# A change to a kernel

A Trainium2 kernel in Tile. Each change is traced through the code before it is run; then its result is given, and at the end why.

## The inputs

From the reference program:

~~~python
kernel_name = 'mk_seq_postln_d1_jaxref_r4_d1c03f'
~~~

The reference program's inputs, by name, type and shape:

~~~text
L0_attn_hidden_state: float32 [2, 1024, 512]
L0_attn_Wq: float32 [512, 512]
L0_attn_bq: float32 [512]
L0_attn_Wk: float32 [512, 128]
L0_attn_bk: float32 [128]
L0_attn_Wv: float32 [512, 128]
L0_attn_bv: float32 [128]
L0_attn_Wo: float32 [512, 512]
L0_attn_bo: float32 [512]
L0_ffn_gate_w: float32 [32, 512]
L0_ffn_w_gate_up: float32 [32, 512, 704]
L0_ffn_w_down: float32 [32, 352, 512]
L0_ffn_ws_gate_up: float32 [512, 1408]
L0_ffn_ws_down: float32 [704, 512]
~~~

## The kernel

This version passes the check below. Parts that the changes do not touch are left out, as marked.

~~~python
from collections import defaultdict
from contextlib import ExitStack
import concourse.bass as bass
import concourse.tile as tile
from concourse import mybir
from concourse.bass import ds, ts
from concourse.masks import make_identity, make_upper_triangular
from concourse._compat import with_exitstack
F32 = mybir.dt.float32
F32R = mybir.dt.float32r
F16 = mybir.dt.float16
BF16 = mybir.dt.bfloat16
I32 = mybir.dt.int32
U32 = mybir.dt.uint32
AF = mybir.ActivationFunctionType
ALU = mybir.AluOpType
# ... lines 17 to 23 stand in the diff
NT = T // P
KC = D // P
NH, NG, HD = 32, 8, 16
TB = 512
NBLK, BT = T // TB, TB // P
E, K, C, I = 32, 6, 96, 352
GR, EG, TG = 8, 4, 3
SH = 2 * I
NSF = 6
SCALE = 16.0
# ... lines 34 to 40 stand in the diff
    const = ctx.enter_context(tc.tile_pool(name="const", bufs=1))
    mem = ctx.enter_context(tc.tile_pool(name="mem", bufs=1))
    sp = ctx.enter_context(tc.tile_pool(name="sp", bufs=3))
    dram = ctx.enter_context(tc.tile_pool(name="dram", bufs=1, space=DRAM))
    psum = ctx.enter_context(tc.tile_pool(name="psum", bufs=1, space=PSUM))
    def s4(shape, dtype, name):
# ... lines 47 to 53 stand in the diff
    def dtile(name, shape, dtype=F32):
        return dram.tile(shape, dtype, tag=name, name=name)
    x1_d = dtile("x1_d", [NROW, XW])
    acc_d = dtile("acc_d", [NROW, D])
    x1T_d = [dtile(f"x1T_d{k}", [P, KC, TB]) for k in range(NBLK)]
    qd = [[dtile(f"qd{k}_{c}", [3, P, TB], BF16) for c in range(KC)] for k in range(NBLK)]
    kd = [dtile(f"kd{b}", [3, P, S], BF16) for b in range(NB)]
    od = [dtile(f"od{i}", [P, TB]) for i in range(4)]
    rd = [dtile(f"rd{i}", [4, TB]) for i in range(4)]
    wsrc = a["wqkv"].rearrange("(c p) n -> p c n", p=P)
    xsrc = a["xT"].rearrange("(c p) t -> p c t", p=P)
    def fetch_pairs(name, src):
        tiles = []
        for h in range(2):
            st = s4([P, 2, 512], F32, f"{name}{h}")
            nc.sync.dma_start(out=st, in_=src[:, ts(h, 2), :])
            tiles.append(st)
# ... lines 71 to 79 stand in the diff
    nc.sync.dma_start(out=bo_sb, in_=a["bo"].broadcast_to([P, D]))
    gw_sb = fixed_tile("gw_sb", [P, KC, E])
    nc.sync.dma_start(out=gw_sb, in_=a["gwT"].rearrange("(c p) e -> p c e", p=P))
    ident = fixed_tile("ident", [P, P])
    make_identity(nc, ident)
    identb = fixed_tile("identb", [P, P], BF16)
    nc.vector.tensor_copy(identb, ident)
    estack = fixed_tile("estack", [P, E])
    nc.vector.tensor_reduce(estack, ident.rearrange("p (c e) -> p e c", e=E), AX.X, ALU.add)
    eps = fixed_tile("eps", [P, 1])
    nc.gpsimd.memset(eps, EPS)
    mhalf = fixed_tile("mhalf", [P, 1])
    nc.gpsimd.memset(mhalf, -0.5)
    V = []
    for b in range(NB):
        V.append([s4([P, 4, NG, 32], F32, f"v{b}_{h}") for h in range(2)])
        for h in range(2):
            nc.gpsimd.memset(V[b][h], 1.0)
    kpair = [s4([99, 2, S], BF16, f"kst{i}") for i in range(2)]
    for kp in kpair:
        nc.gpsimd.memset(kp[96:99, :, :], 1.0)
    def kst(u):
        return kpair[(u % 4) // 2][:, u % 2, :]
    def split(pair, src, how="av"):
        hi, lo = pair
        if how[0] == "a":
            nc.scalar.copy(hi, src)
        elif how[0] == "v":
            nc.vector.tensor_copy(hi, src)
        else:
            nc.gpsimd.tensor_scalar(hi, src, 1.0, 0.0, ALU.mult, ALU.add)
        (nc.vector if how[1] == "v" else nc.gpsimd).tensor_tensor(lo, src, hi.bitcast(F32), ALU.subtract)
    def pair(name, n=512, rows=P):
        t = (s4 if n > 256 else s2)([P, 2, n], F32R, name)
        return t[:rows, 0, :], t[:rows, 1, :]
    def products(ps, weights, data):
        n = len(weights)
        k = 0
        for (wh, wl), (dh, dl) in zip(weights, data):
            for l, r in ((wh, dh), (wl, dh), (wh, dl)):
                nc.tensor.matmul(ps, lhsT=l, rhs=r, start=(k == 0), stop=(k == 3 * n - 1))
                k += 1
                yield 1
    def cut(p, cols):
        return p[0][:, cols], p[1][:, cols]
    wkv = [pair(f"wkv{c}", 256) for c in range(KC)]
    wq = [pair(f"wq{c}") for c in range(KC)]
    xs = {}
    def split_x(k, how):
# ... lines 129 to 140 stand in the diff
        yield from products(ps, w, xs[k])
        bias = b_sb[:, m : m + 1]
        if m == 1:
            vT = s2([P, TB], F32, f"vT{k}")
            nc.scalar.activation(vT, ps, AF.Identity, bias=bias)
            yield -1
# ... lines 147 to 156 stand in the diff
        if fast:
            nc.scalar.activation(p3[:, 0, :], ps, AF.Identity, bias=bias)
            nc.vector.scalar_tensor_tensor(r, ps, bias, p3[:, 0, :], ALU.add, ALU.subtract)
        else:
            q = s2([P, TB], F32, f"q{k}_{m}")
            nc.scalar.activation(q, ps, AF.Identity, bias=bias)
            nc.gpsimd.tensor_scalar(p3[:, 0, :], q, 1.0, 0.0, ALU.mult, ALU.add)
            nc.gpsimd.tensor_tensor(r, q, p3[:, 0, :], ALU.subtract)
        nc.gpsimd.tensor_scalar(p3[:, 1, :], r, 1.0, 0.0, ALU.mult, ALU.add)
        nc.gpsimd.tensor_tensor(p3[:, 2, :], r, p3[:, 1, :], ALU.subtract)
        if not fast:
            yield -2
        dst = kd[k // 2][:, :, ts(k % 2, TB)] if m == 0 else qd[k][m - 2]
        nc.sync.dma_start(out=dst.rearrange("n p t -> p n t"), in_=p3)
    units = [(k, g) for k in range(NBLK) for g in range(NG)]
    NU = len(units)
    done = defaultdict(int)
    qst, maxima, o_ps, chunk, att, x1T, kept = {}, {}, {}, {}, {}, {}, {}
    def fetch_stacks(u):
        k, g = units[u]
        src = kd[k // 2][:, ds(g * HD, HD), :]
        for r0, n, p in ((0, 3, 0), (48, 2, 1), (80, 1, 2)):
            nc.sync.dma_start(
                out=kst(u)[r0 : r0 + n * HD, :], in_=src[p : p + 1].broadcast_to([n, HD, S])
            )
        q = s4([99, 4, TB], BF16, f"qst{u}")
        qst[u] = q
        src = qd[k][g // 2][:, ts(g % 2, 64), :]
        for r0, n in ((0, 3), (48, 2), (80, 1)):
            nc.sync.dma_start(
                out=q[r0 : r0 + n * HD, :, :].rearrange("r j t -> r (j t)"),
                in_=src[0:n].rearrange("n (d j) t -> n d (j t)", j=4),
            )
    def max_steps(u, i):
        if i == 0:
            maxima[u] = sp.tile([P, 4, BT, 2], F32, tag="mx", name=f"mx{u}")
        qt = i // 2
        for j in (2 * (i % 2), 2 * (i % 2) + 1):
            for h in range(2):
                ps = bank("mx", [P, 512], f"pm{u}_{i}_{j}_{h}")
                nc.tensor.matmul(
                    ps, lhsT=qst[u][0:96, j, ts(qt, P)], rhs=kst(u)[0:96, ts(h, 512)], start=True, stop=True
                )
                nc.vector.tensor_reduce(maxima[u][:, j, qt, h : h + 1], ps, AX.X, ALU.max)
                yield
    def max_place(u):
        neg = sp.tile([P, 16], F32, tag="neg", name=f"neg{u}")
        nc.vector.tensor_reduce(
            neg, maxima.pop(u).rearrange("p j q h -> p (j q) h"), AX.X, ALU.max, negate=True
        )
        n3 = sp.tile([P, 3, 16], BF16, tag="n3", name=f"n3_{u}")
        nc.gpsimd.tensor_scalar(n3[:, 0, :], neg, 1.0, 0.0, ALU.mult, ALU.add)
        r = sp.tile([P, 16], F32, tag="nr", name=f"nr{u}")
        nc.gpsimd.tensor_tensor(r, neg, n3[:, 0, :], ALU.subtract)
# ... lines 211 to 216 stand in the diff
        nc.scalar.copy(nT, pt)
        yield
        nc.sync.dma_start(out=qst[u][96:99, :, :].rearrange("n j (q t) -> n (j q) t", t=P), in_=nT)
    def scores(u, kt, j, es):
        ps = bank("sc", [P, 512], f"ps{u}_{kt}_{j}")
        nc.tensor.matmul(ps, lhsT=kst(u)[:, ts(kt, P)], rhs=qst[u][:, j, :], start=True, stop=True)
        if j % 2 == 0:
            es.append(s4([P, 2, 512], F32, f"e{u}_{kt}_{j}"))
        nc.scalar.activation(es[-1][:, j % 2, :], ps, AF.Exp, scale=1.0 / HD**0.5)
    def weigh(u, kt, es):
        k, g = units[u]
        if kt == 0:
            o_ps[u] = bank("o", [P, TB], f"po{u}")
        for j in range(4):
            nc.tensor.matmul(
                o_ps[u][32 * j : 32 * j + 32, :],
                lhsT=V[k // 2][kt // 4][:, kt % 4, g, :],
                rhs=es[j // 2][:, j % 2, :],
                start=(kt == 0),
                stop=(kt == 7),
            )
    def leave(u):
        k, g = units[u]
        c, s = g // 2, g % 2
        half = slice(64 * s, 64 * s + 64)
        o = s2([P, TB], F32, f"o{u}")
        nc.scalar.copy(o, o_ps.pop(u))
        yield
        o_d, r_d = od[u % 4], rd[u % 4]
        nc.sync.dma_start(out=o_d, in_=o)
        yield
        rows = o_d.rearrange("(j r) t -> j r t", r=32)
        den = sp.tile([P, 16], F32, tag="den", name=f"den{u}")
        nc.sync.dma_start(out=den, in_=rows[:, HD, :].rearrange("j (q t) -> j q t", t=16))
        if s == 0:
# ... lines 252 to 263 stand in the diff
            nc.gpsimd.tensor_tensor(t, un, rec, ALU.mult)
            split(att[k, c], t, "pp")
            del chunk[k, c]
# ... lines 267 to 308 stand in the diff
        while done["x1T", k] < BT:
            yield -1
        for h in range(2):
            nc.sync.dma_start(out=x1T_d[k][:, ts(h, 2), :], in_=x1T[k][h])
        ps = bank("m", [P, TB], f"pr{k}")
        for c in range(KC):
            nc.tensor.matmul(
                ps[32 * c : 32 * c + 32, :],
                lhsT=gw_sb[:, c, :],
                rhs=x1T[k][c // 2][:, c % 2, :],
                start=True,
                stop=True,
            )
# ... lines 322 to 327 stand in the diff
            yield 2
        nc.vector.tensor_copy(logits[:, ts(k, BT), :], pl)
        done["logits", k] = 1
    def integers(name, n, base=0, step=1, channel=0, dtype=F32):
        i = s2([P, n], I32, f"{name}_i")
        nc.gpsimd.iota(i, pattern=[[step, n]], base=base, channel_multiplier=channel)
        f = fixed_tile(name, [P, n], dtype)
        nc.gpsimd.tensor_copy(f, i)
        return f
    col_e = integers("col_e", E)
    col_c = integers("col_c", C, dtype=F16)
    tok1 = integers("tok1", NT, base=1, step=P, channel=1)
    spare_row = integers("spare_row", 1, base=T, channel=1)
    tri32 = s2([P, P], F32, "tri32")
    make_upper_triangular(nc, tri32, val=1.0, diag=False)
    tri = fixed_tile("tri", [P, P], BF16)
    nc.gpsimd.tensor_copy(tri, tri32)
    ones = fixed_tile("ones", [P, P], BF16)
    nc.gpsimd.memset(ones, 1.0)
    taken = fixed_tile("taken", [P, NT + 1, E], BF16)
    nc.gpsimd.memset(taken[:, 0, :], 0.0)
    ids = fixed_tile("ids", [C, E])
    nc.gpsimd.memset(ids, 0.0)
    rows = fixed_tile("rows", [C, E], I32)
    def choose(k):
        def small(name, shape, dtype=F32):
            return sp.tile([P] + shape, dtype, tag=name, bufs=1, name=f"{name}{k}")
        while not done["logits", k]:
            yield -1
        lg = logits[:, ts(k, BT), :]
        gs = small("gs", [BT, GR])
        nc.vector.tensor_reduce(
            gs.rearrange("p t g -> p (t g)"), lg.rearrange("p t (g e) -> p (t g) e", e=EG), AX.X, ALU.max
        )
        gv = small("gv", [BT, 8])
        gi = small("gi", [BT, 8], U32)
        for t in range(BT):
            nc.vector.max(gv[:, t, :], gs[:, t, :])
            nc.vector.max_index(gi[:, t, :], gv[:, t, :], gs[:, t, :])
        gif = small("gif", [BT, TG])
        nc.vector.tensor_copy(gif, gi[:, :, 0:TG])
        one_g = small("one_g", [BT, TG, GR])
        nc.vector.tensor_tensor(
            one_g.rearrange("p t k g -> p (t k) g"),
            col_e[:, :GR].unsqueeze(1).broadcast_to([P, BT * TG, GR]),
            gif.rearrange("p t k -> p (t k)").unsqueeze(2).broadcast_to([P, BT * TG, GR]),
            ALU.is_equal,
        )
        keep_g = small("keep_g", [BT, GR])
        nc.vector.tensor_reduce(keep_g, one_g.rearrange("p t k g -> p t g k"), AX.X, ALU.add)
        masked = small("masked", [BT, E])
        nc.vector.tensor_tensor(
            masked.rearrange("p t (g e) -> p (t g) e", e=EG),
            lg.rearrange("p t (g e) -> p (t g) e", e=EG),
            keep_g.rearrange("p t g -> p (t g)").unsqueeze(2).broadcast_to([P, BT * GR, EG]),
# ... lines 383 to 388 stand in the diff
            nc.vector.max(tv[:, t, :], masked[:, t, :])
            nc.vector.max_index(ti[:, t, :], tv[:, t, :], masked[:, t, :])
        tif = small("tif", [BT, K])
        nc.vector.tensor_copy(tif, ti[:, :, 0:K])
# ... lines 393 to 404 stand in the diff
            tif.rearrange("p t k -> p (t k)").unsqueeze(2).broadcast_to([P, BT * K, E]),
            ALU.is_equal,
        )
        sel = small("sel", [BT, E], BF16)
        with nc.allow_low_precision("zeros and ones"):
            nc.vector.tensor_reduce(sel, hot.rearrange("p (t k) e -> p t e k", k=K), AX.X, ALU.add)
        for t in range(BT):
            n = BT * k + t
            nc.vector.tensor_tensor(taken[:, n + 1, :], taken[:, n, :], sel[:, t, :], ALU.add)
        what = small("what", [BT * K, E], F16)
        for t in range(BT):
            n = BT * k + t
            nc.gpsimd.tensor_tensor(
                what[:, ts(t, K), :],
                hot[:, ts(t, K), :],
# ... lines 420 to 426 stand in the diff
        ps = bank("m", [P, BT, E], f"pos{k}")
        flat = ps.rearrange("p t e -> p (t e)")
        nc.tensor.matmul(flat, lhsT=tri, rhs=sel.rearrange("p t e -> p (t e)"), start=True, stop=False)
        nc.tensor.matmul(
            flat,
            lhsT=ones,
            rhs=taken[:, ts(k, BT), :].rearrange("p t e -> p (t e)"),
            start=False,
# ... lines 435 to 440 stand in the diff
            nc.vector.tensor_tensor(
                hot[:, ts(t, K), :],
                hot[:, ts(t, K), :],
                pos[:, t : t + 1, :].broadcast_to([P, K, E]),
                ALU.mult,
            )
# ... lines 447 to 469 stand in the diff
            )
            yield 0.25
        nc.vector.tensor_tensor(ids, ids, ps[:C, :], ALU.add)
        if k == NBLK - 1:
            none = small("none", [E])
            nc.vector.tensor_scalar(none[:C], ids, 0.0, None, ALU.is_equal)
            nc.vector.tensor_scalar(none[:C], none[:C], spare_row[:C], None, ALU.mult)
# ... lines 477 to 510 stand in the diff
        sg = s2([P, TB], F32, f"ss{k}_{n}")
        nc.scalar.activation(sg[sl, :], pg[0:m, :], AF.Silu)
        nc.vector.tensor_tensor(sg[sl, :], pu[sl, :], sg[sl, :], ALU.mult)
# ... lines 514 to 529 stand in the diff
        src = a["wgu"][e].rearrange("(c p) n -> p c n", p=P)
        w1[e] = []
        for i, n in enumerate((2 * P, 2 * P, 2 * IC[2])):
            t = s4([P, KC, n], F32, f"w1_{e}_{i}")
            nc.sync.dma_start(out=t, in_=src[:, :, ds(2 * P * i, n)])
            w1[e].append(t)
        ta, tb = s4([P, 2, D], F32, f"w2a_{e}"), s2([P, D], F32, f"w2b_{e}")
        nc.sync.dma_start(out=ta, in_=a["wdn"][e, 0 : 2 * P, :].rearrange("(c p) n -> p c n", p=P))
# ... lines 538 to 544 stand in the diff
            in_=x1_d[:, :],
            in_offset=bass.IndirectOffsetOnAxis(ap=rows[:, e : e + 1], axis=0),
        )
    def expert_turn(e):
        ps = bank("m", [P, KC, C], f"pt{e}")
        for c in range(KC):
# ... lines 551 to 571 stand in the diff
            split((t[:m, 0, n, :], t[:m, 1, n, :]), sg[:m, n, :], "vv")
        he[e] = [(t[:m, 0, n, :], t[:m, 1, n, :]) for n, m in enumerate(IC)]
    def expert_down(e):
        ps = bank("mx", [P, D], f"py{e}")
        for _ in products(ps[:C, :], he.pop(e), w2.pop(e)):
            pass
        y = s2([C, D], F32, f"ye{e}")
        nc.scalar.activation(y, ps[:C, :], AF.Copy, scale=xg[e][:, D + e : D + e + 1])
        nc.gpsimd.indirect_dma_start(
            out=acc_d[:, :],
            out_offset=bass.IndirectOffsetOnAxis(ap=rows[:, e : e + 1], axis=0),
            in_=y,
# ... lines 584 to 592 stand in the diff
        fixed[it].append(gen)
# ... lines 594 to 631 stand in the diff
    def events(it):
# ... lines 633 to 650 stand in the diff
            u, kt = divmod(it, 8)
            um, im = divmod(it + LEAD, 8)
            if im == 0 and 0 < um <= NU:
# ... lines 654 to 659 stand in the diff
                    scores(u, kt, j, es)
                next(steps, None)
                if j == 1:
                    background(it, 2.5 if on else 7)
            next(steps, None)
# ... lines 665 to 740 stand in the diff
        return np.asarray(inputs[name])
    x = given("L0_attn_hidden_state").reshape(T, D)
    def queries(w):
        return w.reshape(-1, 4, 2, 4, HD).transpose(0, 1, 2, 4, 3).reshape(-1, D)
    wq, bq = queries(given("L0_attn_Wq")), queries(given("L0_attn_bq"))
    wsgu = given("L0_ffn_ws_gate_up")
    order = np.concatenate(
        [np.arange(n * P, min(n * P + P, SH)) + i * SH for n in range(NSF) for i in range(2)]
    )
    cols = np.concatenate([np.arange(0, 2 * P), I + np.arange(0, 2 * P), np.arange(2 * P, I), I + np.arange(2 * P, I)])
    arrays = {
        "x": x,
        "xT": x.T,
        "wqkv": np.concatenate([given("L0_attn_Wk"), given("L0_attn_Wv"), wq], axis=1),
        "bqkv": np.concatenate([given("L0_attn_bk"), given("L0_attn_bv"), bq[0]]).reshape(6, P).T,
        "wo": given("L0_attn_Wo"),
        "bo": given("L0_attn_bo").reshape(1, D),
        "gwT": given("L0_ffn_gate_w").T,
        "wgu": given("L0_ffn_w_gate_up")[:, :, cols],
        "wdn": given("L0_ffn_w_down"),
        "wsgu": wsgu[:, order],
        "wsdn": given("L0_ffn_ws_down"),
    }
    return {f"in_{n}": np.ascontiguousarray(v) for n, v in arrays.items()}
def kernel(**inputs):
    import concourse.bacc as bacc
    from concourse.bass_utils import run_bass_kernel_spmd
# ... lines 768 to 773 left out
    args["out"] = nc.dram_tensor("out_0", (T, D), F32, kind="ExternalOutput").ap()
# ... lines 775 to 777 left out
    return r.results[0]["out_0"].reshape(NB, S, D)
~~~

## The check

Each version is built for the chip and then run in the instruction-level simulator with its race detector on. The run must end, and the outputs must be finite and agree with the reference within bounds. A version can fail by a data race, a semaphore race, a deadlock, NaN or inf, wrong values, a read of memory that it has not written, or a refusal by the build. The simulator fills memory that was never written with NaN and refuses most reads of bytes that still belong to an earlier tile. Tile gives a tile its slot at its first write; tiles of one tag take their slots in the order in which the code first writes them, while other ready work may be reordered; a deadlock over slots is found when the kernel is built.

## Change 1, to the kernel above

~~~diff
--- before.py
+++ after.py
@@ -17,7 +17,7 @@
 AX = mybir.AxisListType
 PSUM = bass.MemoryType.PSUM
 DRAM = bass.MemoryType.DRAM
-PE, SP = mybir.EngineType.PE, mybir.EngineType.SP
+ENGINES = {getattr(mybir.EngineType, n) for n in ("PE", "SP", "Activation", "DVE", "Pool")}
 P = 128
 NB, S, D = 2, 1024, 512
 T = NB * S
@@ -34,7 +34,8 @@
 EPS = 1e-5
 XW = D + E
 NROW = T + C
-LEAD = 13
+EL = 6
+LEAD = 12
 @with_exitstack
 def attention_moe_kernel(ctx: ExitStack, tc: tile.TileContext, a: dict):
     nc = tc.nc
@@ -47,7 +48,11 @@
         return mem.tile(shape, dtype, tag="s4", bufs=NS4, name=name)
     def s2(shape, dtype, name):
         return mem.tile(shape, dtype, tag="s2", bufs=NS2, name=name)
+    turns = []
     def bank(tag, shape, name, dtype=F32):
+        if tag == "m" and turns:
+            turns.append(turns.pop(0))
+            tag = turns[0]
         return psum.tile(shape, dtype, tag=tag, bufs={"sc": 3, "mx": 3, "o": 1, "m": 1}[tag], name=name)
     def fixed_tile(name, shape, dtype=F32):
         return const.tile(shape, dtype, tag=name, name=name)
@@ -71,9 +76,8 @@
         return [tiles[c // 2][:, c % 2, :] for c in range(KC)]
     st_kv = s4([P, KC, 2 * P], F32, "st_kv")
     nc.sync.dma_start(out=st_kv, in_=wsrc[:, :, 0 : 2 * P])
-    st_x = {0: fetch_pairs("st_x0", xsrc[:, :, 0:TB])}
+    st_x = {k: fetch_pairs(f"st_x{k}", xsrc[:, :, ts(k, TB)]) for k in range(2)}
     st_q = fetch_pairs("st_q", wsrc[:, :, 2 * P :])
-    st_x[1] = fetch_pairs("st_x1", xsrc[:, :, TB : 2 * TB])
     b_sb = fixed_tile("b_sb", [P, 6])
     nc.sync.dma_start(out=b_sb, in_=a["bqkv"])
     bo_sb = fixed_tile("bo_sb", [P, D])
@@ -129,12 +133,6 @@
         xs[k] = [pair(f"x{k}_{c}") for c in range(KC)]
         for c in range(KC):
             split(xs[k][c], st_x[k][c], how)
-    for c in range(KC):
-        split(wkv[c], st_kv[:, c, :])
-    split_x(0, "av")
-    for c in range(KC):
-        split(wq[c], st_q[c], "ap")
-    split_x(1, "av")
     def project_in(k, m, fast, tag="m"):
         w = [cut(wkv[c], ts(m, P)) if m < 2 else cut(wq[c], ts(m - 2, P)) for c in range(KC)]
         ps = bank(tag, [P, TB], f"pp{k}_{m}")
@@ -147,10 +145,10 @@
             pt = bank(tag, [P, BT, P], f"pvt{k}")
             for i in range(BT):
                 nc.tensor.transpose(pt[:, i, :], vT[:, ts(i, P)], ident)
+                yield 1
             nc.scalar.copy(
                 V[k // 2][k % 2][:, :, :, 0:HD], pt.rearrange("p i (g d) -> p i g d", d=HD)
             )
-            yield 4
             return
         p3 = s4([P, 3, TB], BF16, f"p3_{k}_{m}")
         r = s2([P, TB], F32, f"r{k}_{m}")
@@ -211,6 +209,7 @@
         nc.gpsimd.tensor_scalar(n3[:, 1, :], r, 1.0, 0.0, ALU.mult, ALU.add)
         nc.gpsimd.tensor_tensor(n3[:, 2, :], r, n3[:, 1, :], ALU.subtract)
         yield
+        yield
         pt = bank("mx", [48, P], f"pn{u}", BF16)
         nc.tensor.transpose(pt, n3.rearrange("p n c -> p (n c)"), identb)
         nT = sp.tile([48, P], BF16, tag="nT", name=f"nT{u}")
@@ -252,12 +251,13 @@
             chunk[k, c] = s2([P, TB], F32, f"un{k}_{c}"), s2([P, TB], F32, f"rec{k}_{c}")
         un, rec = chunk[k, c]
         nc.sync.dma_start(out=un[half, :], in_=rows[:, 0:HD, :])
+        yield
         rden = sp.tile([P, 16], F32, tag="rden", name=f"rden{u}")
         nc.vector.reciprocal(rden, den)
-        yield
         nc.sync.dma_start(out=r_d.rearrange("j (q t) -> (j q) t", t=16), in_=rden)
         yield
         nc.sync.dma_start(out=rec[half, :], in_=r_d.unsqueeze(1).broadcast_to([4, HD, TB]))
+        yield
         if s:
             att[k, c] = pair(f"at{k}_{c}")
             t = s2([P, TB], F32, f"t{k}_{c}")
@@ -267,42 +267,45 @@
     wo = []
     def load_wo():
         st = fetch_pairs("st_wo", a["wo"].rearrange("(c p) n -> p c n", p=P))
+        yield
+        yield
         for c in range(KC):
             wo.append(pair(f"wo{c}"))
             split(wo[c], st[c], "ap")
-    def norm_scale(var, name):
-        s = sp.tile([P, 2], F32, tag="ns", name=name)
-        nc.gpsimd.tensor_tensor(s[:, 1:2], var, eps, ALU.add)
-        nc.gpsimd.tensor_tensor(s[:, 0:1], s[:, 1:2], mhalf, ALU.pow)
-        return s[:, 0:1]
+            yield
     def stats(y, name):
         st = sp.tile([P, 6], F32, tag="st", name=f"st_{name}")
         nc.vector.bn_stats(st, y)
-        mv = sp.tile([P, 2], F32, tag="mv", name=f"mv_{name}")
+        mv = sp.tile([P, 2], F32, tag="mv", bufs=6, name=f"mv_{name}")
         nc.vector.bn_aggr(mv, st)
-        return mv[:, 0:1], norm_scale(mv[:, 1:2], f"ns_{name}")
+        s = sp.tile([P, 2], F32, tag="ns", bufs=6, name=f"ns_{name}")
+        nc.gpsimd.tensor_tensor(s[:, 1:2], mv[:, 1:2], eps, ALU.add)
+        nc.gpsimd.tensor_tensor(s[:, 0:1], s[:, 1:2], mhalf, ALU.pow)
+        return mv[:, 0:1], s[:, 0:1]
     def project_out(k, i):
         t = BT * k + i
         xr = s2([P, D], F32, f"xr{t}")
         nc.sync.dma_start(out=xr, in_=a["x"][ts(t, P), :])
+        yield -2
         nc.gpsimd.tensor_tensor(xr, xr, bo_sb, ALU.add)
-        yield -1
         ps = bank("m", [P, D], f"pj{t}")
         yield from products(ps, [cut(att[k, c], ts(i, P)) for c in range(KC)], wo)
         y = s2([P, D], F32, f"y{t}")
         nc.vector.tensor_tensor(y, ps, xr, ALU.add)
+        yield -1
         mean, rstd = stats(y, f"a{t}")
+        yield -2
         nc.vector.tensor_scalar(y, y, mean, rstd, ALU.subtract, ALU.mult)
-        yield -3
+        yield -1
         nc.sync.dma_start(out=x1_d[ts(t, P), 0:D], in_=y)
         if i == 0:
             x1T[k] = [s4([P, 2, TB], F32, f"x1T{k}_{h}") for h in range(2)]
         ps = bank("m", [P, KC, P], f"px{t}")
         for c in range(KC):
             nc.tensor.transpose(ps[:, c, :], y[:, ts(c, P)], ident)
+            yield 1
         for h in range(2):
             nc.scalar.copy(x1T[k][h][:, :, ts(i, P)], ps[:, ts(h, 2), :])
-        yield 4
         done["x1T", k] += 1
     logits = fixed_tile("logits", [P, NT, E])
     def route(k):
@@ -322,6 +325,7 @@
         l4 = s2([P, TB], F32, f"l4_{k}")
         nc.scalar.copy(l4, ps)
         yield 4
+        yield -1
         pl = bank("m", [P, BT, E], f"pl{k}")
         for i in range(BT):
             nc.tensor.matmul(pl[:, i, :], lhsT=l4[:, ts(i, P)], rhs=estack, start=True, stop=True)
@@ -383,6 +387,7 @@
             ALU.mult,
         )
         nc.vector.tensor_scalar(masked, masked, 0.0, None, ALU.add)
+        yield -1
         tv = small("tv", [BT, 8])
         ti = small("ti", [BT, 8], U32)
         for t in range(BT):
@@ -393,12 +398,13 @@
         ex = small("ex", [BT, E])
         nc.vector.tensor_tensor(ex, masked, tv[:, :, 0:1].broadcast_to([P, BT, E]), ALU.subtract)
         nc.scalar.activation(ex, ex, AF.Exp)
+        yield -1
         den = small("rt_den", [BT])
         nc.vector.tensor_reduce(den, ex, AX.X, ALU.add)
         nc.vector.reciprocal(den, den)
         nc.vector.tensor_scalar(den, den, SCALE, None, ALU.mult)
         nc.vector.tensor_tensor(ex, ex, den.unsqueeze(2).broadcast_to([P, BT, E]), ALU.mult)
-        hot = s4([P, BT * K, E], F32, f"hot{k}")
+        hot = s2([P, BT * K, E], F16, f"hot{k}")
         nc.vector.tensor_tensor(
             hot,
             col_e.unsqueeze(1).broadcast_to([P, BT * K, E]),
@@ -420,7 +426,7 @@
                 tok1[:, n : n + 1].unsqueeze(2).broadcast_to([P, K, E]),
                 ALU.mult,
             )
-        yield -6
+        yield -2
         nc.sync.dma_start(
             out=x1_d[ts(k, TB), D:XW].rearrange("(t p) e -> p t e", p=P), in_=ex
         )
@@ -435,6 +441,7 @@
             stop=True,
         )
         yield 1
+        yield -1
         pos = small("pos", [BT, E])
         nc.vector.tensor_copy(pos, ps)
         for t in range(BT):
@@ -447,23 +454,24 @@
         slot = small("slot", [BT * K], F16)
         with nc.allow_low_precision("integers up to 2048"):
             nc.vector.tensor_reduce(slot, hot, AX.X, ALU.add)
+        yield -1
         where = []
-        for h in range(2):
-            w = s4([P, BT * K // 2, C], F16, f"where{k}_{h}")
+        for h in range(3):
+            w = s2([P, BT * K // 3, C], F16, f"where{k}_{h}")
             nc.vector.tensor_tensor(
                 w,
-                col_c.unsqueeze(1).broadcast_to([P, BT * K // 2, C]),
-                slot[:, ts(h, BT * K // 2)].unsqueeze(2).broadcast_to([P, BT * K // 2, C]),
+                col_c.unsqueeze(1).broadcast_to([P, BT * K // 3, C]),
+                slot[:, ts(h, BT * K // 3)].unsqueeze(2).broadcast_to([P, BT * K // 3, C]),
                 ALU.is_equal,
             )
             where.append(w)
-        yield -4
+        yield -2
         ps = bank("m", [P, E], f"ids{k}")
         n = BT * K
         for j in range(n):
             nc.tensor.matmul(
                 ps[:C, :],
-                lhsT=where[2 * j // n][:, j % (n // 2), :],
+                lhsT=where[3 * j // n][:, j % (n // 3), :],
                 rhs=what[:, j, :],
                 start=(j == 0),
                 stop=(j == n - 1),
@@ -477,34 +485,41 @@
             nc.vector.tensor_tensor(ids, ids, none[:C], ALU.add)
             nc.vector.tensor_scalar(ids, ids, -1.0, None, ALU.add)
             nc.vector.tensor_copy(rows, ids)
+            done["rows"] = 1
+    def choose_all():
+        for k in range(NBLK):
+            yield from choose(k)
     wsrc_gu = a["wsgu"].rearrange("(c p) n -> p c n", p=P)
     NF = SH * 2 // P
-    wsg, wsd, hs = {}, {}, {}
-    def shared_weights(f):
-        st = s2([P, KC, P], F32, f"st_sg{f}")
-        nc.sync.dma_start(out=st, in_=wsrc_gu[:, :, ts(f, P)])
+    wsg, wsd, hs, staged = {}, {}, {}, {}
+    def shared_fetch(f):
+        staged[f] = s2([P, KC, P], F32, f"st_sg{f}")
+        nc.sync.dma_start(out=staged[f], in_=wsrc_gu[:, :, ts(f, P)])
+    def shared_weights(f, how="av"):
         t = s4([P, 2, KC, P], F32R, f"wsg{f}")
-        split((t[:, 0], t[:, 1]), st, "av")
+        split((t[:, 0], t[:, 1]), staged.pop(f), how)
         wsg[f] = [(t[:, 0, c, :], t[:, 1, c, :]) for c in range(KC)]
+    def chunk_rows(n):
+        return slice(0, P) if n < NSF - 1 else slice(64, P)
+    def shared_fetch_down(n):
+        r = chunk_rows(n)
+        staged["d", n] = s2([P, D], F32, f"st_sd{n}")
+        nc.sync.dma_start(out=staged["d", n][r, :], in_=a["wsdn"][ds(n * P, r.stop - r.start), :])
     def shared_weights_down(n):
-        m0, m = (0, P) if n < NSF - 1 else (64, 64)
-        st = s2([P, D], F32, f"st_sd{n}")
-        nc.sync.dma_start(out=st[m0 : m0 + m, :], in_=a["wsdn"][ds(n * P, m), :])
-        t = pair(f"wsd{n}")
-        t = tuple(x[m0 : m0 + m, :] for x in t)
-        split(t, st[m0 : m0 + m, :], "av")
+        r = chunk_rows(n)
+        t = tuple(x[r, :] for x in pair(f"wsd{n}"))
+        split(t, staged.pop(("d", n))[r, :], "av")
         wsd[n] = t
-    def shared_data(k):
+    def shared_fetch_data(k):
         st_x[k] = fetch_pairs(f"st_y{k}", x1T_d[k])
-        split_x(k, "av")
     def shared_up(k, n):
         if n < NSF - 1:
-            pg, pu = bank("sc", [P, TB], f"sg{k}_{n}"), bank("sc", [P, TB], f"su{k}_{n}")
+            pg, pu = bank("mx", [P, TB], f"sg{k}_{n}"), bank("mx", [P, TB], f"su{k}_{n}")
             yield from products(pg, wsg[2 * n], xs[k])
             yield from products(pu, wsg[2 * n + 1], xs[k])
             m0, m = 0, P
         else:
-            pg = pu = bank("sc", [P, TB], f"sg{k}_{n}")
+            pg = pu = bank("mx", [P, TB], f"sg{k}_{n}")
             yield from products(pg, wsg[2 * n], xs[k])
             m0, m = 64, 64
         sl = slice(m0, m0 + m)
@@ -514,16 +529,16 @@
         h = tuple(x[sl, :] for x in pair(f"sh{k}_{n}"))
         split(h, sg[sl, :], "av")
         hs[k, n] = h
+    def shared_residual(t):
+        staged["y", t] = s2([P, D], F32, f"sy{t}")
+        nc.scalar.dma_start(out=staged["y", t], in_=x1_d[ts(t, P), 0:D])
     def shared_down(k, i):
         t = BT * k + i
-        y = s2([P, D], F32, f"sy{t}")
-        nc.sync.dma_start(out=y, in_=x1_d[ts(t, P), 0:D])
-        ps = bank("mx", [P, D], f"sd{t}")
+        ps = bank("sc", [P, D], f"sd{t}")
         yield from products(ps, [cut(hs[k, n], ts(i, P)) for n in range(NSF)], [wsd[n] for n in range(NSF)])
+        y = staged.pop(("y", t))
         nc.vector.tensor_tensor(y, ps, y, ALU.add)
-        kept["acc", t] = y
-    def shared_store(t):
-        nc.sync.dma_start(out=acc_d[ts(t, P), :], in_=kept.pop(("acc", t)))
+        nc.gpsimd.dma_start(out=acc_d[ts(t, P), :], in_=y)
     IC = (P, P, I - 2 * P)
     w1, w2, xg, xgT, he = {}, {}, {}, {}, {}
     def expert_load(e):
@@ -538,7 +553,7 @@
         nc.sync.dma_start(out=tb[: IC[2], :], in_=a["wdn"][e, 2 * P : I, :])
         w2[e] = [ta[:, 0, :], ta[:, 1, :], tb[: IC[2], :]]
     def expert_gather(e):
-        xg[e] = s4([C, XW], F32, f"xg{e}")
+        xg[e] = mem.tile([C, XW], F32, tag="xg", bufs=3, name=f"xg{e}")
         nc.gpsimd.indirect_dma_start(
             out=xg[e],
             out_offset=None,
@@ -551,21 +566,24 @@
             nc.tensor.transpose(ps[:, c, :], xg[e][:, ts(c, P)], ident[:C, :C])
         xgT[e] = s2([P, KC, C], F32, f"xgT{e}")
         nc.scalar.copy(xgT[e], ps)
+    def expert_weights(e):
         w = []
         for n in range(3):
             p = tuple(x[: IC[n], :] for x in pair(f"w2s{e}_{n}"))
             split(p, w2[e][n], ("av", "av", "ap")[n])
             w.append(p)
         w2[e] = w
-    def expert_up(e):
+    def expert_up(e, between=None):
         pg, pu = bank("sc", [P, 3, C], f"pg{e}"), bank("sc", [P, 3, C], f"pu{e}")
         for ps, i in ((pg, 0), (pu, 1)):
+            if i and between:
+                between()
             for n, m in enumerate(IC):
                 for c in range(KC):
                     w = w1[e][i][:, c, ts(n, P)] if n < 2 else w1[e][2][:, c, ds(i * m, m)]
                     nc.tensor.matmul(ps[:m, n, :], lhsT=w, rhs=xgT[e][:, c, :], start=(c == 0), stop=(c == KC - 1))
         sg = s2([P, 3, C], F32, f"se{e}")
-        t = s4([P, 2, 3, C], F32R, f"he{e}")
+        t = mem.tile([P, 2, 3, C], F32R, tag="he", bufs=2, name=f"he{e}")
         for m, n in ((P, slice(0, 2)), (IC[2], slice(2, 3))):
             nc.scalar.activation(sg[:m, n, :], pg[:m, n, :], AF.Silu)
             nc.vector.tensor_tensor(sg[:m, n, :], pu[:m, n, :], sg[:m, n, :], ALU.mult)
@@ -584,9 +602,6 @@
             in_offset=None,
             compute_op=ALU.add,
         )
-    def run(gen):
-        for _ in gen:
-            pass
     fixed = defaultdict(list)
     spare = []
     def begin(it, gen):
@@ -594,38 +609,57 @@
     def plain(f, *args):
         f(*args)
         yield
-    for m in range(2, 6):
-        spare.append([-LEAD, project_in(1, m, False)])
     def more_x(k):
         st_x[k] = fetch_pairs(f"st_x{k}", xsrc[:, :, ts(k, TB)])
         yield
-        split_x(k, "ap")
+        yield
+        xs[k] = []
+        for c in range(KC):
+            xs[k].append(pair(f"x{k}_{c}"))
+            split(xs[k][c], st_x[k][c], "ap")
+            if c % 2:
+                yield
+        done["x", k] = 1
+    def later(k, m):
+        while not done["x", k]:
+            yield -1
+        yield from project_in(k, m, False)
+    for k, m in [(0, 4), (0, 5)] + [(1, m) for m in range(2, 6)]:
+        spare.append([-LEAD, project_in(k, m, False)])
     for k in (2, 3):
-        begin(4 + 3 * (k - 2), more_x(k))
-    for m, k in [(0, 2), (0, 3), (1, 2), (1, 3)] + [(m, k) for k in (2, 3) for m in range(2, 6)]:
-        spare.append([10, project_in(k, m, False)])
-    begin(70, plain(load_wo))
+        begin(-LEAD + 6 * (k - 2), more_x(k))
+    for m, k in [(0, 2), (1, 2), (0, 3), (1, 3)] + [(m, k) for k in (2, 3) for m in range(2, 6)]:
+        spare.append([-LEAD, later(k, m)])
+    begin(60, load_wo())
+    spare.append([8 * NU - LEAD, choose_all()])
     for u in range(NU):
         k, g = units[u]
         begin(8 * u + 9, leave(u))
         if g == NG - 1:
             for i in range(BT):
-                spare.append([8 * u + 17 + i, project_out(k, i)])
+                spare.append([8 * u + 16 + i, project_out(k, i)])
             spare.append([8 * u + 24, route(k)])
         if u > 1:
             begin(8 * (u - 1) - LEAD - 1, plain(fetch_stacks, u))
-    debt, active = [0.0], []
+    debt, active, free = [0.0], [], [-99]
     def background(it, budget):
         debt[0] = min(debt[0] + budget, 4)
         while debt[0] > 0:
-            task = active.pop() if active else next((task for task in spare if task[0] <= it), None)
-            if task is None:
+            if active:
+                task = active.pop()
+            elif free[0] > it:
                 return
+            else:
+                task = next((task for task in spare if task[0] <= it), None)
+                if task is None:
+                    return
             n = next(task[1], None)
             if n is None:
                 spare.remove(task)
+                free[0] = it if turns else it + 1
             elif n < 0:
                 task[0] = it - n
+                free[0] = it if turns else it + 1
             else:
                 debt[0] -= n
                 active.append(task)
@@ -633,18 +667,87 @@
         for gen in fixed.pop(it, []):
             if next(gen, "end") != "end":
                 fixed[it + 1].append(gen)
-    zero = s2([P, D + E], F32, "zero") if False else s4([C, XW], F32, "zero")
+    zero = mem.tile([C, XW], F32, tag="xg", bufs=3, name="zero")
     nc.gpsimd.memset(zero, 0.0)
-    with tc.manual_schedule(engines={PE, SP}):
+    def run(gen):
+        for _ in gen:
+            pass
+    def stream():
+        shared_fetch_data(0)
+        for f in range(4):
+            shared_fetch(f)
+        yield
+        yield
+        yield
+        split_x(0, "vv")
+        for f in range(2):
+            shared_weights(f, "vv")
+        yield
+        for f in range(2, 4):
+            shared_weights(f, "vv")
+        yield
+        loaded = 0
+        for k in range(NBLK + 1):
+            for n in range(NSF):
+                if k == 0:
+                    for f in range(2 * n + 4, min(2 * n + 6, NF)):
+                        shared_fetch(f)
+                    if n == NSF - 1:
+                        for i in range(3):
+                            shared_fetch_down(i)
+                if k < NBLK:
+                    yield from shared_up(k, n)
+                if k == 0:
+                    for f in range(2 * n + 4, min(2 * n + 6, NF)):
+                        shared_weights(f)
+                if k == 1 and n < 2:
+                    for i in range(3 * n, 3 * n + 3):
+                        shared_weights_down(i)
+                    if n == 0:
+                        for i in range(3, 6):
+                            shared_fetch_down(i)
+                if k + 1 < NBLK:
+                    if n == 3:
+                        while not done["logits", k + 1]:
+                            yield
+                        shared_fetch_data(k + 1)
+                    if n == 4:
+                        split_x(k + 1, "av")
+                if k == NBLK - 1:
+                    while loaded < (0, 1, 2, 3, 4, 6)[n]:
+                        expert_load(loaded)
+                        loaded += 1
+                if k and 1 <= n < NSF - 1:
+                    shared_residual(BT * k - BT + n - 1)
+                if k == NBLK and n == 2:
+                    while not done["rows"]:
+                        yield
+                    for e in range(3):
+                        expert_gather(e)
+                    expert_weights(0)
+                if k and n >= 2:
+                    yield from shared_down(k - 1, n - 2)
+    with tc.manual_schedule(engines=ENGINES):
         nc.sync.dma_start(out=x1_d[T:NROW, :], in_=zero)
         nc.sync.dma_start(out=acc_d[T:NROW, :], in_=zero[:, 0:D])
-        for n, (k, m) in enumerate([(0, 0), (1, 0), (0, 2), (0, 1), (1, 1), (0, 3), (0, 4), (0, 5)]):
-            run(project_in(k, m, True, "sc"))
-            if n == 2:
-                fetch_stacks(0)
-                fetch_stacks(1)
+        for c in range(KC):
+            split(wkv[c], st_kv[:, c, :])
+        split_x(0, "av")
+        run(project_in(0, 0, True, "sc"))
+        run(project_in(0, 1, True, "sc"))
+        split_x(1, "av")
+        run(project_in(1, 0, True, "sc"))
+        for c in range(KC):
+            split(wq[c], st_q[c], "ap")
+        run(project_in(0, 2, True, "sc"))
+        fetch_stacks(0)
+        fetch_stacks(1)
+        run(project_in(1, 1, True, "sc"))
+        run(project_in(0, 3, True, "sc"))
+        turns.append("sc")
         before = None
         last = 8 * NU
+        shared = stream()
         for it in range(-LEAD, last + 2):
             events(it)
             on = 0 <= it < last
@@ -654,6 +757,8 @@
                 begin(it, max_place(um - 1))
                 events(it)
             steps = max_steps(um, im) if um < NU else iter(())
+            if it == -1:
+                turns.clear()
             es = []
             for j in range(4):
                 if on:
@@ -665,76 +770,56 @@
             if before is not None:
                 weigh(*before)
             before = (u, kt, es) if on else None
-        stream = []
-        pre = {}
-        for k in range(NBLK + 1):
-            for n in range(NSF):
-                if k < NBLK:
-                    stream.append(("up", k, n))
-                if k and n >= 2:
-                    stream.append(("down", k - 1, n - 2))
-        it = last + 1
-        for k in range(NBLK):
-            spare.append([it + 12 + 9 * k, choose(k)])
-        shared_data(0)
-        for f in range(4):
-            shared_weights(f)
-        loaded = 0
-        for what, k, n in stream:
-            if what == "up" and k == 0:
-                for f in range(2 * n + 4, min(2 * n + 6, NF)):
-                    shared_weights(f)
-            if what == "up" and k == 0 and n >= 3:
-                shared_weights_down(2 * n - 6)
-                shared_weights_down(2 * n - 5)
-            if what == "up" and n == 4 and k + 1 < NBLK:
-                while k + 1 == NBLK - 1 and not done["logits", k + 1]:
+            if um >= NU:
+                next(shared)
+        turns.extend("mo")
+        count = 0
+        for _ in shared:
+            count += 1
+            if count % 6 == 0:
+                if count % 12 == 0:
+                    it += 1
                     events(it)
-                    background(it, 4)
-                    it += 1
-                shared_data(k + 1)
-            if what == "up" and k == NBLK - 1 and n % 2 == 1:
-                expert_load(loaded)
-                loaded += 1
-            work = shared_up(k, n) if what == "up" else shared_down(k, n)
-            count = 0
-            for _ in work:
-                count += 1
-                if count % 6 == 0:
-                    if count % 12 == 0:
-                        it += 1
-                        events(it)
-                    background(it, 4)
-            if what == "down":
-                begin(it + 1, plain(shared_store, BT * k + n))
+                background(it, 4)
         while fixed or spare:
             it += 1
             events(it)
             background(it, 4)
-        for e in range(3):
-            expert_gather(e)
         expert_turn(0)
         for e in range(E):
+            if e + EL < E:
+                expert_load(e + EL)
             if e + 3 < E:
-                expert_load(e + 3)
                 expert_gather(e + 3)
-            expert_up(e)
             if e + 1 < E:
+                expert_weights(e + 1)
+            if e == E - 1:
+                expert_up(e, lambda: expert_down(e - 1))
+            else:
+                expert_up(e)
                 expert_turn(e + 1)
-            if e:
-                expert_down(e - 1)
+                if e:
+                    expert_down(e - 1)
         expert_down(E - 1)
+        ys = []
         for t in range(0, NT, 2):
             y = s4([P, 2, D], F32, f"ly{t}")
             nc.sync.dma_start(out=y, in_=acc_d[ts(t // 2, 2 * P), :].rearrange("(t p) n -> p t n", p=P))
-            kept["y", t] = y
-        for t in range(0, NT, 2):
-            y = kept["y", t]
-            for i in range(2):
-                mean, rstd = stats(y[:, i, :], f"l{t + i}")
-                nc.vector.tensor_scalar(y[:, i, :], y[:, i, :], mean, rstd, ALU.subtract, ALU.mult)
-            nc.sync.dma_start(out=a["out"][ts(t // 2, 2 * P), :].rearrange("(t p) n -> p t n", p=P), in_=y)
-NS4, NS2 = 38, 20
+            ys.append(y)
+        known = []
+        for t in range(NT + 2):
+            if t < NT:
+                known.append(stats(ys[t // 2][:, t % 2, :], f"l{t}"))
+            if t >= 2:
+                y, (mean, rstd) = ys[t // 2 - 1], known[t - 2]
+                shift = sp.tile([P, 1], F32, tag="sh", name=f"sh{t}")
+                nc.vector.scalar_tensor_tensor(shift, mean, -1.0, rstd, ALU.mult, ALU.mult)
+                nc.scalar.activation(y[:, t % 2, :], y[:, t % 2, :], AF.Identity, bias=shift, scale=rstd)
+                if t % 2:
+                    nc.sync.dma_start(
+                        out=a["out"][ts(t // 2 - 1, 2 * P), :].rearrange("(t p) n -> p t n", p=P), in_=y
+                    )
+NS4, NS2 = 36, 18
 def layout(inputs):
     import numpy as np
     def given(name):
~~~

### Trace

1. Hunks in diff order.
- `ENGINES` replaces `PE, SP`: all five engines now run in written order inside `tc.manual_schedule`.
- `LEAD` goes 13→12, and `EL = 6` is new.
- `turns` redirects tag `m`: first to `sc`, later alternating `m` and `o`.
- The `st_x` fetches are reordered, and the input splits move inside the schedule.
- Yields move in `project_in`, `max_place`, `leave`, `load_wo`, `project_out` and `route`.
- `mv` and `ns` get 6 buffers.
- `hot` becomes F16 in s2, and `where` becomes three s2 tiles.
- Shared-expert fetches are separated from their splits. `shared_up` uses `mx` and `shared_down` uses `sc`. The residual load goes on the scalar queue and the store on the gpsimd queue.
- `xg` (3 buffers) and `he` (2 buffers) leave s4, and `zero` joins tag `xg`.
- `expert_weights` is split off from `expert_turn`.
- `stream()` is rewritten, and so are the expert loop and the final norm. `NS4, NS2` goes 38, 20 → 36, 18.

2. Space. Before: 38·4096 + 20·2048 = 196608 bytes. After: 36·4096 + 18·2048 = 184320, plus xg 3·2176 = 6528 and he 2·2304 = 4608, giving 195456. Extra `mv`, `ns` and `sh` buffers add a few hundred bytes, less than the 1152 saved. The build has room.

3. Does F16 `hot` lose values or outgrow its slot? 24·32·2 = 1536 bytes, under 2048. A `where` tile is 8·96·2 = 1536 bytes. Positions stay at most 2047, exact in F16. The index `where[3 * j // n][:, j % (n // 3), :]` with n = 24 gives j=0 → (0,0), j=8 → (1,0), j=23 → (2,7). The indices agree.

4. Final norm: `shift` = mean·(-1)·rstd and Identity(scale·y + bias) = (y − mean)·rstd. At t=2 it takes `ys[0]` and `known[0]`; at t=17 it takes `ys[7]` and `known[15]`, storing rows `ts(7, 2P)`. Six `mv` and `ns` buffers cover the lag of two. This is right.

5. Is the `pos` bank held across `yield -1` harmful? With `turns` empty, `free[0] = it + 1` blocks other tasks, and `choose_all` stands ahead of every `project_out` in `spare`, so it resumes first. With `turns` = m, o, another task may take the other bank in between, and two short tasks might reach the same bank. That leaves a possible hazard whose exact timing is not settled here.

6. Steady expert loop, xg: `expert_gather(e + 3)` needs `xg[e]` released, whose last read is the scale in `expert_down(e)`, one trip later. Pool waits there. Before that down, PE needs `w2[e]`, split one trip earlier, and `he(e)`, split on Vector; the Scalar hi copies before it need s4 slots. Pool's pending lo half of `w2s{e+1}_2` reads `tb`, an s2 tile, and is not needed by `expert_down(e)`. No cycle comes from this.

7. Steady s4 count at trip e+1, after `expert_load(e+7)` and `expert_weights(e+2)`: w1 of e+1..e+7 is 21, ta of e+2..e+7 with ta(e+2) not yet freed is 6, and w2s of e, e+1, e+2 is 9. The total is 36, exactly `NS4`. It fits, with none to spare.

8. The same count for the stream at k=3.
- Standing: wsg 11 (`NF` = 1408//128), wsd 6, xs[3] 4, hs[2] 6. All have s4 size: `pair` with n=512 calls `s4`, and wsg calls `s4` directly.
- Each `expert_load` takes 4 in s4: three w1 tiles and `ta`.
- n=3, after three loads: wsg 3 + xs 4 + wsd 6 + hs[2] 6 + hs[3] 4 + 12 = 35.
- n=4: wsg 8 and 9 are gone before hs(3,4) is written, which makes 34. The fourth load then takes two slots and waits for wsg 10 and xs, freed by PE in `shared_up(3,5)`. This proceeds.
- n=5: hs(3,5) is written and the table entry 6 issues loads 4 and 5. `shared_down(2,3)` then frees hs[2]. Live: loads 24 + wsd 6 + hs[3] 6 = 36. All slots are taken.

9. Next, k=4. `shared_up` is skipped. At n=2, once `rows` is done, the gathers are issued (own tag), then `expert_weights(0)`, and only afterwards `yield from shared_down(k - 1, n - 2)`, that is `shared_down(3,0)`. The first operation of `expert_weights(0)` is `nc.scalar.copy(hi, src)` into `w2s0_0`, a new s4 tile. Which slot can it take? w1 of experts 0..5 is read only by `expert_up`, much later. `ta` of expert 0 is read by this very split and the next one. `ta` of 1..5 is read later still. hs[3] and wsd are read by every `shared_down(3,i)`, since `products` runs over all six n for each i. So the first possible release is after the matmuls of `shared_down(3,3)`.

10. Can PE reach `shared_down(3,3)` while Scalar is stuck? The tag is `sc` with 3 buffers. Downs 0, 1 and 2 fill the three banks. Down 3 needs the bank of down 0, released by `nc.vector.tensor_tensor(y, ps, y, ALU.add)`. On Vector that add stands behind the lo half of `w2s0_0`, `tensor_tensor(lo, src, hi...)`, which reads the hi written by the blocked Scalar copy. DVE is in `ENGINES`, so the add cannot be moved ahead.

11. The cycle: Scalar hi copy of `w2s0_0` → s4 slot → release of hs[3] or wsd → PE down 3 → `sc` bank of down 0 → Vector add → Vector lo of `w2s0_0` → Scalar hi copy. Background tasks hold no s4 tile here: `rows` done means `choose(3)` has ended, and `hot` and `where` are in s2. Could the last loads still be without slots, leaving room? They are first written earlier in tag order, so they precede `w2s0_0`. With the old 38 slots, `w2s0_0` and `w2s0_1` would fit and `ta` of expert 0 would supply the third; with 36 neither fits.

12. Remaining places. The residual loads for n=3 and n=4 are also behind the Scalar copy, which only adds to the block. For e=31, `expert_down(30)` between the gate and up halves uses `mx` and `he(30)`, both available. `wo`, `later` and `done["x", k]` are set before use.

13. Weighing: step 11 depends on fixed order and exact slot counts, not on timing, so it is met when slots are assigned at build. The bank hazard of step 5 is only possible and would be of the same kind. Space, values and indices showed no fault. The forecast is a deadlock over s4 slots at `expert_weights(0)`.

Verdict before the run: it deadlocks (chance of passing: 13 in 100).

### Result

The version deadlocked.

~~~text
DeadlockException: Deadlock detected!
Tile wsd5_10756 (needed by I-10757, InstTensorCopy from kernel.py::110) is waiting for a slot of tag 's4' of pool 'mem' (bufs=36); all of that tag's slots are held by at3_0_8676, at3_1_9287, at3_2_9860, at3_3_10382, sh0_0_10279, sh0_1_10339, sh0_2_10393, sh0_3_10497, sh0_4_10562, sh0_5_10607, sh1_0_10680, sh1_1_10747, wo0_2985, wo1_3030, wo2_3065, wo3_3101, wsd0_10683, wsd1_10686, wsd2_10689, wsd3_10750, wsd4_10753, wsg0_9954, wsg10_10500, wsg1_9957, wsg2_9996, wsg3_9999, wsg4_10282, wsg5_10285, wsg6_10342, wsg7_10345, wsg8_10396, wsg9_10399, x1_0_10565, x1_1_10566, x1_2_10567, x1_3_10568.
Tile px12_10823 (needed by I-10824, InstMatmult from kernel.py::305) is waiting for a slot of tag 'm' of pool 'psum' (bufs=1); all of that tag's slots are held by pj14_10736.
If the tiles on a line above must be live at the same time, raise bufs= for their tag or give some of them another tag.
  line 860, in kernel: with tile.TileContext(nc) as tc:
~~~

## Trying a fix

`wsd5` cannot be written: `wo` 4, `at3` 4, `wsg` 11, `x1` 4, `sh0` 6, `sh1` 2 and `wsd` 5 fill all 36 `s4` slots. `px12` waits for the bank of `pj14`, whose Vector add follows the blocked split, so `project_out(3, i)` cannot free `at3` and `wo`. `NS4` 36, with Scalar and Vector now in written order, set this off. A repair can finish block 3's projections first. The same slip recurs: `split_x(k + 1)` at n = 4 reaches 37 before `shared_up(k, 5)` frees `x`, and step 11 shows `expert_weights(0)` blocking Scalar. Both move behind those frees. `pos` likewise keeps its bank over `yield -1`, as step 5 warns. Raising `NS4` would cost space.

~~~diff
--- before.py
+++ after.py
@@ -442,7 +442,7 @@
         )
         yield 1
-        yield -1
         pos = small("pos", [BT, E])
         nc.vector.tensor_copy(pos, ps)
+        yield -1
         for t in range(BT):
             nc.vector.tensor_tensor(
@@ -702,4 +702,6 @@
                         shared_weights(f)
                 if k == 1 and n < 2:
+                    while done["x1T", NBLK - 1] < BT:
+                        yield
                     for i in range(3 * n, 3 * n + 3):
                         shared_weights_down(i)
@@ -712,5 +714,5 @@
                             yield
                         shared_fetch_data(k + 1)
-                    if n == 4:
+                    if n == NSF - 1:
                         split_x(k + 1, "av")
                 if k == NBLK - 1:
@@ -725,5 +727,4 @@
                     for e in range(3):
                         expert_gather(e)
-                    expert_weights(0)
                 if k and n >= 2:
                     yield from shared_down(k - 1, n - 2)
@@ -786,4 +787,5 @@
             events(it)
             background(it, 4)
+        expert_weights(0)
         expert_turn(0)
         for e in range(E):
~~~

During the new wait at most 32 `s4` tiles are live, including `x1T3`; afterwards `wo` and `at3` are free. The moved input split peaks at 35, or 36 with `x1T3`, and the first expert split follows every `shared_down(3, i)`. No buffer is added. The expert loads still overbook `s4` briefly, and they block SP. The remaining risk is another cycle over `s2` or the `m` and `o` banks, since the wait shifts the background tasks. Chance of passing: 72 in 100.

The patched version passed the check.

The check's pass confirms that the patch cures the `s4` deadlock. The patched version was not run on a chip. No run tested a hunk alone, so the moved input split, `expert_weights(0)` and `pos` hunks are unproven. The input split peaks at 34 without `x1T3`, not "35".

## Why change 1 failed

The deciding rule is in the code: `ENGINES` fixes the written order on Vector and Scalar too, so a reader that would free a bank cannot pass a split that waits for a slot. The earlier kernel fixed only PE and SP and had 38 slots. There the scheduler could move a ready add ahead of a blocked split.

On a chip. The build stops while the instructions are being ordered, so no program exists and nothing reaches a chip.

The trace in hindsight. The outcome was foreseen by a wrong cause. Steps 8 to 11 decided it with the right kind of cycle, but at `expert_weights(0)`. Within `stream()` the trace counted only k=3 and k=4, so it missed the `wsd` writes at k=1.

Step 13 is false where it forecasts "a deadlock over s4 slots at `expert_weights(0)`": the build stopped earlier.

Step 5 left open the banks shared by background tasks, and the result shows such a bank in the cycle.

No run showed the second deadlock. Its count, 24 + 6 + 6 = 36, holds on recount, and the patched version moves that split behind the releases.

To carry over. When a change puts more engines in written order, or cuts a shared tag's slots, count the live tiles at every first write of a tile of that tag from the first block on, with the background tasks' tiles included. For each full point, check whether the releasing matmul waits on a bank whose reader is queued behind that same write.
